# A change to a kernel

A Trainium2 kernel in raw Bass. Each change is traced through the code before it is run; then its result is given, and at the end why.

## The inputs

From the reference program:

~~~python
kernel_name = 'mk_gps_d1_gnn_r8_4ab911'
~~~

The reference program's inputs, by name, type and shape:

~~~text
x: float32 [1250, 1024]
src: int32 [20000]
dst: int32 [20000]
L0_gnn_W: float32 [1024, 1024]
L0_gnn_a: float32 [1, 2048]
L0_mix_proj_mat: float32 [64, 128]
L0_mix_wq: float32 [1024, 1024]
L0_mix_bq: float32 [1024]
L0_mix_wk: float32 [1024, 1024]
L0_mix_bk: float32 [1024]
L0_mix_wv: float32 [1024, 1024]
L0_mix_bv: float32 [1024]
L0_mix_wo: float32 [1024, 1024]
L0_mix_bo: float32 [1024]
L0_mix_ln1_g: float32 [1024]
L0_mix_ln1_b: float32 [1024]
L0_mix_w1: float32 [1024, 512]
L0_mix_b1: float32 [512]
L0_mix_w2: float32 [512, 1024]
L0_mix_b2: float32 [1024]
L0_mix_ln2_g: float32 [1024]
L0_mix_ln2_b: float32 [1024]
L0_ffn_w_gate: float32 [512, 1024]
L0_ffn_w_up: float32 [512, 1024]
L0_ffn_w_down: float32 [1024, 512]
~~~

## The kernel

This version passes the check below. Parts that the changes do not touch are left out, as marked.

~~~python
from contextlib import ExitStack
import concourse.bass as bass
from concourse import mybir
ALU = mybir.AluOpType
ACT = mybir.ActivationFunctionType
AX = mybir.AxisListType
F32 = mybir.dt.float32
F32R = mybir.dt.float32r
BF16 = mybir.dt.bfloat16
FP16 = mybir.dt.float16
I32 = mybir.dt.int32
U16 = mybir.dt.uint16
N, D = 1250, 1024
# ... lines 14 to 23 left out
HEADS, DH, KMAP = 16, 64, 128
# ... lines 25 to 29 left out
MAGIC = 12582912.0
# ... lines 31 to 37 left out
class Core:
# ... lines 39 to 51 left out
    def wait_x(self, engine, i, slot):
        engine.wait_ge(self.x_loaded[slot], self.x_base + MOVED + MOVED // 2 * (i - slot))
# ... lines 54 to 67 left out
    def wo_lo(self, dve, k):
        hi, lo = self.wo_parts(k)
        dve.wait_ge(self.wo_hi_ready, k + 1)
        dve.tensor_tensor(lo, self.raw[:, k % RAW, :], f32(hi), ALU.subtract).then_inc(self.wo_lo_ready, 1)
# ... lines 72 to 74 left out
    def attention_lo(self, dve, i):
        dve.wait_ge(self.at_hi_ready, i + 1)
        dve.tensor_tensor(self.at_lo[i % 2][:], self.at_in[:, i % 2], f32(self.at_hi[i % 2][:]), ALU.subtract).then_inc(self.at_lo_ready, 1)
    def passed(self, engine):
        engine.sem_inc(self.waits_passed, 1)
# ... lines 80 to 90 left out
def count_and_second_norm(core):
    nc, inp = core.nc, core.inp
    x2_hi, x2_lo = core.x2_hi, core.x2_lo
    with ExitStack() as ctx:
# ... lines 95 to 156 left out
        def groups_of(engine, t, registers):
            engine.reg_load(list(registers), span_i[0:1, :, t:t + 1].rearrange("p a t -> p (a t)"))
            return (engine.snap(registers[0], min_val=0, max_val=CHUNKS - 1), engine.snap(registers[1], min_val=1, max_val=CHUNKS))
# ... lines 160 to 178 left out
        def _(pool):
# ... lines 180 to 196 left out
            def inverse_root(at, mean_sq, rstd):
                pool.tensor_tensor(rstd[:], mean_sq[:], minus_half[:], ALU.pow).then_inc(s_rstd, 1)
                pool.wait_ge(s_rstd, at + 1)
                for n in range(2):
# ... lines 201 to 204 left out
                    pool.tensor_scalar(core.tmp[:], core.root[:], -0.5, 1.5, ALU.mult, ALU.add).then_inc(s_rstd, 1)
# ... lines 206 to 209 left out
            pool.tensor_scalar(core.var[:], core.var[:], 1.0 / D, 0.0, ALU.mult, ALU.add).then_inc(s_rstd, 1)
            pool.wait_ge(s_rstd, 1)
            pool.tensor_scalar(mean_sq[:], core.var[:], LN_EPS, 0.0, ALU.add, ALU.add).then_inc(s_rstd, 1)
# ... lines 213 to 219 left out
            pool.tensor_scalar(var2[:], var2[:], LN_EPS, 0.0, ALU.add, ALU.add).then_inc(s_rstd, 1)
# ... lines 221 to 225 left out
        def _(act):
            def first_stats(i):
                col = slice(i, i + 1)
# ... lines 229 to 236 left out
            def keep_counts(t):
# ... lines 238 to 240 left out
                for n, (a, w) in enumerate(THIRDS):
                    last = act.activation(kept(t)[:, a:a + w], p_cnt[0:T, t % 2, n, 0:w], ACT.Copy)
                last.then_inc(s_kept, 1)
            def normalise(i):
                col = slice(i, i + 1)
# ... lines 246 to 279 left out
        def _(dve):
# ... lines 281 to 307 left out
            chain(dve.tensor_scalar(span[:, 0:1], span[:, 0:1], float(CHUNKS), float(CHUNKS - 1), ALU.add, ALU.min))
            chain(dve.tensor_scalar(hit[:, 2], tab[:, 2], float(CHUNKS + 1), None, ALU.add))
            chain(dve.tensor_tensor(hit[:, 1], hit[:, 0], hit[:, 2], ALU.mult))
            chain(dve.tensor_reduce(span[:, 2:3], hit[:, 1], AX.X, ALU.max))
            chain(dve.tensor_scalar(span[:, 3:4], span[:, 0:1], 1.0, None, ALU.add))
# ... lines 313 to 317 left out
            def keep_lo(i):
                dve.wait_ge(s_hi, i + 1)
                cols = slice(i * T, (i + 1) * T)
                dve.tensor_tensor(x2_lo[:, :, cols], x2[:, i % 2], f32(x2_hi[:, :, cols]), ALU.subtract).then_inc(s_lo, 1)
            with dve.register("chunks_done") as done, dve.register("first_chunk") as r0, dve.register("past_chunk") as r1:
# ... lines 323 to 346 left out
                dve.tensor_tensor(core.mix_lo[VALUE][:], core.mix_in[VALUE][:], f32(core.mix_hi[VALUE][:]),
                                  ALU.subtract).then_inc(core.mix_lo_ready[VALUE], 1)
        @block.tensor
        def _(pe):
# ... lines 351 to 381 left out
            with pe.register("chunks_done") as done, pe.register("first_chunk") as r0, pe.register("past_chunk") as r1:
                pe.reg_mov(done, 0)
                def count_tile(t):
                    if t >= 2:
                        pe.wait_ge(s_kept, t - 1)
                    for n, (a, w) in enumerate(THIRDS):
                        pe.matmul(p_cnt[0:T, t % 2, n, 0:w], zeros[:], zero_rows[:, 0:w], start=True, stop=False)
                    first, past = groups_of(pe, t, (r0, r1))
                    with pe.Fori(first, past, HOT):
                        before = pe.snap(done, min_val=0, max_val=NT * (CHUNKS + HOT))
                        for j in range(HOT):
                            pe.wait_ge(s_hot, before + j + 1)
                            for n, (a, w) in enumerate(THIRDS):
# ... lines 395 to 397 left out
                    for n, (a, w) in enumerate(THIRDS):
# ... lines 399 to 407 left out
def node_features(core):
# ... lines 409 to 413 left out
    with ExitStack() as ctx:
# ... lines 415 to 454 left out
        def piece(n):
            which, part = divmod(n, 4)
            weight = inp[("L0_ffn_w_gate", "L0_ffn_w_up", "L0_ffn_w_down")[which]]
            rows = D * 128 // weight.shape[1]
            return weight[part * rows:(part + 1) * rows, :].rearrange("(a p) n -> p a n", p=128)
# ... lines 460 to 469 left out
        def _(pool):
            def load_piece(n):
                pool.dma_start(in_slot(n), piece(n % PIECES)).then_inc(s_f[n % 2], 16)
            def store_piece(n):
                pool.wait_ge(s_wk, n + 1)
                which, part = divmod(n, 4)
                pool.dma_start(core.ternary_dram[which][:, part * D:(part + 1) * D], turned[:, n % 2, :]).then_inc(s_tst[n % 2], 16)
# ... lines 477 to 496 left out
        def _(act):
            def normalise(i):
                core.wait_x(act, i, i % 2)
                col = slice(i, i + 1)
# ... lines 501 to 536 left out
        def _(dve):
            def keep_xt_lo(i):
                dve.wait_ge(s_thi, i + 1)
                dve.tensor_tensor(xt_lo[i % 2].rearrange("p (a k) t -> p a (k t)", a=2), p_tr[:, :, 0:4 * T],
                                  f32(xt_hi[i % 2]).rearrange("p (a k) t -> p a (k t)", a=2),
                                  ALU.subtract).then_inc(s_tlo, 1)
            def keep_h(i):
                dve.wait_ge(s_hhi, i + 1)
                dve.tensor_tensor(h_lo[:, i:i + 1, 0:D].rearrange("p a (b n) -> p (a b) n", b=2), p_h[0:T, i % 2],
                                  f32(h_hi[:, i:i + 1, 0:D]).rearrange("p a (b n) -> p (a b) n", b=2), ALU.subtract)
                for n, dot in enumerate((core.al, core.ar)):
# ... lines 548 to 554 left out
            def ternary_piece(n):
# ... lines 556 to 564 left out
                dve.tensor_tensor(ternary[:, n % 3, :], ternary[:, n % 3, :], below[:], ALU.subtract).then_inc(s_tern, 1)
            keep_xt_lo(0)
            dve.wait_ge(s_a, MOVED)
            for i in range(1, NT + 1):
                if i < NT:
                    keep_xt_lo(i)
                if i == 5:
                    dve.wait_ge(s_tot, 1)
                    dve.tensor_reduce(w_scale[:], p_tot[:, 0:PIECES].rearrange("p (w q) -> p w q", w=3), AX.X, ALU.add).then_inc(s_sc, 1)
# ... lines 574 to 582 left out
        def _(pe):
# ... lines 584 to 591 left out
            def products(i):
# ... lines 593 to 596 left out
                for n in range(2):
                    if n < len(turns):
                        turn(turns[n])
                    cols = slice(n * 512, (n + 1) * 512)
                    for k in range(K8):
                        for m, (left, right) in enumerate(((xt_lo, w_hi), (xt_hi, w_lo), (xt_hi, w_hi))):
                            last = pe.matmul(p_h[0:T, i % 2, n, :], left[i % 2][:, k, :], right[:, k, cols],
# ... lines 604 to 625 left out
def attend_over_edges(core):
# ... lines 627 to 629 left out
    with ExitStack() as ctx:
# ... lines 631 to 695 left out
        def _(pool):
            def weights_lo(i):
                pool.wait_ge(s_ahi, parts_of(i))
                pool.tensor_tensor(a_lo[:, i % 2], z[:, i % 2], f32(a_hi[:, i % 2]), ALU.subtract).then_inc(s_alo, 1)
            def add_b2(i):
                core.wait_x(pool, i, i % 2)
                pool.tensor_tensor(x_in[:, i % 2, :], x_in[:, i % 2, :], b2[:], ALU.add).then_inc(s_xb, 1)
            def add_x(i):
# ... lines 704 to 707 left out
                pool.tensor_tensor(gnn[:, i % 2, :], high[:].rearrange("p a n -> p (a n)")[:, 0:D], x_in[:, i % 2, :],
                                   ALU.add).then_inc(s_gnn, 1)
# ... lines 710 to 759 left out
        def _(dve):
            def scores(n):
# ... lines 762 to 767 left out
                dve.tensor_tensor(here, al_all[:, i * T:(i + 1) * T].rearrange("p (a s) -> p a s", a=1).to_broadcast([T, w, T]),
                                  core.ar[:, first:past].rearrange("p (d a) -> p d a", a=1).to_broadcast([T, w, T]),
                                  ALU.add).then_inc(s_z, 1)
# ... lines 771 to 778 left out
            def first_weights_lo(n):
                i, first, past = PARTS[n]
                dve.wait_ge(s_ahi, n + 1)
                dve.tensor_tensor(a_lo[:, i, first:past], z[:, i, first:past], f32(a_hi[:, i, first:past]),
                                  ALU.subtract).then_inc(s_alo, 1)
            def elu_parts(i):
                dve.wait_ge(s_o, i + 1)
                dve.wait_ge(s_hp, i)
                dve.tensor_scalar(rsum[:, 0:1], p_o[0:T, i % 2, 2, D - 2 * H_COLS:D - 2 * H_COLS + 1], GNN_EPS, None,
                                  ALU.add).then_inc(s_rs, 1)
# ... lines 789 to 792 left out
            def elu_sum(i):
                dve.wait_ge(s_em, i + 1)
                dve.wait_ge(s_hp, i + 1)
                dve.scalar_tensor_tensor(high[:], low[:], -1.0, high[:], ALU.add, ALU.add).then_inc(s_elu, 1)
# ... lines 797 to 813 left out
        def _(pe):
# ... lines 815 to 821 left out
            def products(part):
                i, first, past = PARTS[part]
                pe.wait_ge(s_alo, part + 1)
# ... lines 825 to 827 left out
                for n in range(3):
                    cols = slice(n * H_COLS, (n + 1) * H_COLS)
                    for d in range(first, past):
                        for m, (left, right) in enumerate(((a_lo, h_hi), (a_hi, h_lo), (a_hi, h_hi))):
                            last = pe.matmul(p_o[0:T, i % 2, n, 0:H_COLS], left[:, i % 2, d, :], right[:, d, cols],
# ... lines 833 to 835 left out
            for part in range(len(PARTS)):
                if part == 2:
                    pe.wait_ge(s_alk, 2)
                products(part)
VALUE, KEY, QUERY = 0, 1, 2
MIX_WEIGHTS = ["L0_mix_wv", "L0_mix_wk", "L0_mix_wq"]
COLUMNS = ["L0_mix_ln1_g", "L0_mix_ln1_b", "L0_mix_bk", "L0_mix_bv", "L0_mix_bq", "L0_mix_ln2_g", "L0_mix_ln2_b",
           "L0_mix_b1"]
COLUMN_AT = {name: slice(n * K8, n * K8 + (FF // 128 if name == "L0_mix_b1" else K8)) for n, name in enumerate(COLUMNS)}
COLUMN_COUNT = COLUMN_AT["L0_mix_b1"].stop
STEPS = 5
CHUNK = 2 * T
V_GROUPS = [(0, 3), (3, 3), (6, 4)]
def linear_attention(core):
    nc, inp = core.nc, core.inp
    x2_hi, x2_lo = core.x2_hi, core.x2_lo
    with ExitStack() as ctx:
        def sb(name, shape, dt=F32):
            return ctx.enter_context(nc.sbuf_tensor(name, shape, dt))
        def ps(name, shape):
            return ctx.enter_context(nc.psum_tensor(name, shape, F32))
        w_in, w_hi, w_lo = core.mix_in, core.mix_hi, core.mix_lo
        gnn_w_in, gnn_w_hi, gnn_w_lo = w_in, core.w_hi, core.w_lo
        bias = [core.cols[:, COLUMN_AT[f"L0_mix_b{n}"]] for n in "vkq"]
        proj = sb("proj", [128, 2, KMAP])
        proj_hi = sb("proj_hi", [128, 2, KMAP], F32R)
        proj_lo = sb("proj_lo", [128, 2, KMAP], F32R)
        half_pi = sb("half_pi", [128, 1])
        k_hi = sb("k_hi", [128, N], F32R)
        k_lo = sb("k_lo", [128, N], F32R)
        q_hi = sb("q_hi", [128, N], F32R)
        q_lo = sb("q_lo", [128, N], F32R)
        v_t = sb("v_t", [128, N])
        v_hi = sb("v_hi", [T, NT, 128], F32R)
        v_lo = sb("v_lo", [T, NT, 128], F32R)
        whole = sb("whole_turns", [128, 2, 512])
        part = sb("part_turn", [128, 2, 512])
        away = whole
        cs = sb("cos_sin", [128, 2, 1024])
        cs_hi = sb("cos_sin_hi", [128, 2, 1024], F32R)
        cs_lo = sb("cos_sin_lo", [128, 2, 1024], F32R)
        kv_t = sb("kv_t", [128, 4, 128])
        kv_hi = sb("kv_hi", [128, 4, 128], F32R)
        kv_lo = sb("kv_lo", [128, 4, 128], F32R)
        attn_t = core.attn_t
        p_w = ps("p_w", [128, 3, 512])
        p_p = ps("p_p", [128, 2, 512])
        p_kv = ps("p_kv", [128, 512])
        p_at = ps("p_at", [128, 512])
        p_tr = ps("p_tr5", [128, 4, 128])
        s_w, s_whi, s_wlo = core.mix_loaded, core.mix_hi_ready, core.mix_lo_ready
        s_zero = core.sem("zeros_written5")
        s_proj = core.sem("projection_loaded")
        s_prep = core.sem("projection_step")
        s_prod = core.sem("third_product_done")
        s_kqhi = core.sem("key_or_query_hi_kept")
        s_klo = core.sem("keys_kept")
        s_qlo = core.sem("queries_kept")
        s_vt = core.sem("values_kept")
        s_tr = core.sem("transposes_done5")
        s_trhi = core.sem("transposed_hi_kept")
        s_trlo = core.sem("transposed_kept")
        s_p = core.sem("phases_in_psum")
        s_whole = core.sem("whole_turns_ready")
        s_part = core.sem("part_turns_ready")
        s_away = core.sem("part_turns_abs_ready")
        s_cs = core.sem("cos_sin_ready")
        s_cshi = core.sem("cos_sin_hi_ready")
        s_cslo = [core.sem(f"cos_sin_lo_ready{i}") for i in range(2)]
        s_added = core.sem("step_added_to_kv")
        s_kvt = core.sem("kv_copied")
        s_at = core.sem("attention_in_psum")
        s_atk = core.sem("attention_kept")
        s_st = core.attention_stored
        s_gw = [core.sem(f"gnn_w_loaded{i}") for i in range(3)]
        s_gwhi = core.sem("gnn_w_hi_ready")
        s_gwlo = core.sem("gnn_w_lo_ready")
        block = ctx.enter_context(nc.Block())
        def done(j, k):
            return 2 * STEPS * j + k + 1
        def slot_free(engine, sem, j, k):
# ... lines 917 to 922 stand in the diff
            return buf[0:T, slot].rearrange("p (i h c m) -> p i h c m", i=2, h=2, c=2)
        def step_view(buf, k, c):
            if k < STEPS:
                return buf[0:T, k % 2].rearrange("p (i c m) -> p i c m", i=4, c=2)[:, :, c, :]
            return buf[:, k % 2, 0:4 * CHUNK].rearrange("p (h c t) -> p h c t", h=2, c=2)[:, :, c, :]
        def flat(buf, k):
            return buf[0:T, k % 2, 0:512] if k < STEPS else buf[:, k % 2, 0:2 * CHUNK]
        def rows(buf, k):
            if k < STEPS:
                return flat(buf, k).rearrange("p (i m) -> p i m", i=4)
            return flat(buf, k).rearrange("p (h t) -> p h t", h=2)
        def full(buf, k):
            return buf[0:T, k % 2, :] if k < STEPS else buf[:, k % 2, 0:4 * CHUNK]
        @block.sync
        def _(sp):
            sp.wait_ge(s_zero, 1)
            for h in range(2):
                sp.dma_start(proj[h * DH:(h + 1) * DH, h, :], inp["L0_mix_proj_mat"]).then_inc(s_proj, 16)
            for p in range(2):
                sp.wait_ge(core.counts_stored[p], MOVED * NT // 2)
                core.load_x(sp, p, p)
            def store(j):
                sp.wait_ge(s_atk, STEPS * j + STEPS)
                sp.dma_start(core.attn_dram[bass.ds(j * 128, 128), :], attn_t[:]).then_inc(s_st, 16)
            with sp.Fori(0, PAIRS - 1) as j:
                for which in (KEY, VALUE, QUERY):
                    sp.wait_ge(s_wlo[which], j + 1)
                    core.load_mix(sp, which, j + 1)
                store(j)
            for k in range(K8):
                if k < 3:
                    sp.wait_ge(s_wlo[k], PAIRS)
                else:
                    sp.wait_ge(s_gwlo, k - 2)
                sp.dma_start(gnn_w_in[k % 3][:].rearrange("p k n -> p (k n)"), inp["L0_gnn_W"][k * 128:(k + 1) * 128, :]
                             ).then_inc(s_gw[k % 3], 16)
            store(PAIRS - 1)
        @block.gpsimd
        def _(pool):
            pool.memset(proj[:], 0.0).then_inc(s_zero, 1)
            pool.memset(half_pi[:], HALF_PI).then_inc(s_zero, 1)
            pool.memset(f32(kv_hi[:]), 0.0).then_inc(s_zero, 1)
            pool.memset(f32(kv_lo[:]), 0.0).then_inc(s_zero, 1)
            def split_lo(which, j):
                pool.wait_ge(s_whi[which], j + 1)
                pool.tensor_tensor(w_lo[which][:], w_in[which][:], f32(w_hi[which][:]), ALU.subtract).then_inc(s_wlo[which], 1)
            def keep_lo(j, k):
                pool.wait_ge(s_cshi, done(j, k))
                pool.tensor_tensor(full(cs_lo, k), full(cs, k), f32(full(cs_hi, k)), ALU.subtract).then_inc(s_cslo[0], 1)
            pool.wait_ge(s_proj, 32)
            pool.tensor_scalar(proj[:], proj[:], 1.0 / (DH ** 0.5 * 2 * 3.141592653589793), None, ALU.mult).then_inc(s_prep, 1)
            pool.wait_ge(s_prep, 1)
            pool.tensor_copy(proj_hi[:], proj[:]).then_inc(s_prep, 1)
            pool.wait_ge(s_prep, 2)
            pool.tensor_tensor(proj_lo[:], proj[:], f32(proj_hi[:]), ALU.subtract).then_inc(s_prep, 1)
            def pair(j, more):
                keep_lo(j, 0)
                if more:
                    split_lo(KEY, j + 1)
                keep_lo(j, 2)
                if more:
                    split_lo(VALUE, j + 1)
                keep_lo(j, 4)
                if more:
                    split_lo(QUERY, j + 1)
                keep_lo(j, 6)
                keep_lo(j, 8)
            with pool.Fori(0, PAIRS - 1) as j:
                pair(j, True)
            pair(PAIRS - 1, False)
        @block.scalar
        def _(act):
            def split_hi(which, j):
                act.wait_ge(s_w[which], 16 * j + 16)
                act.activation(w_hi[which][:], w_in[which][:], ACT.Copy).then_inc(s_whi[which], 1)
            def keep_run(which, j, n):
                a, w = THIRDS[n]
                act.wait_ge(s_prod, 9 * j + 3 * which + n + 1)
                core.passed(act)
                out = (v_t, k_hi, q_hi)[which]
# ... lines 1003 to 1008 left out
            def keep_kv(j):
                act.wait_ge(s_tr, 4 * j + 4)
                for h in range(2):
                    last = act.activation(kv_hi[:, 2 * h:2 * h + 2, h * DH:(h + 1) * DH],
                                          p_tr[:, 2 * h:2 * h + 2, h * DH:(h + 1) * DH], ACT.Copy, scale=1.0 / KMAP)
                last.then_inc(s_trhi, 1)
            def cos_sin(j, k):
                act.wait_ge(s_part, done(j, k))
                if not (isinstance(j, int) and j == 0 and k < 2):
                    act.wait_ge(s_cslo[k % 2], lo_done(j, k) - 1)
                act.activation(step_view(cs, k, 1), rows(part, k), ACT.Sin, scale=TWO_PI)
                act.wait_ge(s_away, done(j, k))
                act.activation(step_view(cs, k, 0), rows(away, k), ACT.Sin, scale=TWO_PI,
                               bias=half_pi[0:T if k < STEPS else 128, :]).then_inc(s_cs, 1)
                act.wait_ge(s_cs, done(j, k))
                if k < 2:
                    if not (isinstance(j, int) and j == 0):
                        act.wait_ge(s_at, STEPS * j + k - 1)
                elif k < STEPS + 2:
                    act.wait_ge(s_added, STEPS * j + k - 1)
                else:
                    act.wait_ge(s_at, STEPS * j + k - 1 - STEPS)
# ... lines 1031 to 1036 left out
            def keep_attention(j, c):
                act.wait_ge(s_at, STEPS * j + c + 1)
                act.activation(attn_t[:, c * CHUNK:(c + 1) * CHUNK], p_at[:, 0:CHUNK], ACT.Copy).then_inc(s_atk, 1)
# ... lines 1040 to 1048 left out
            def pair(j, more):
                keep_run(QUERY, j, 0)
                if more:
                    split_hi(KEY, j + 1)
                cos_sin(j, 2)
                keep_run(QUERY, j, 1)
                if more:
                    split_hi(VALUE, j + 1)
                cos_sin(j, 3)
                keep_run(QUERY, j, 2)
                cos_sin(j, 4)
                if more:
                    keep_run(VALUE, j + 1, 0)
                    split_hi(QUERY, j + 1)
                cos_sin(j, 5)
                if more:
                    keep_run(VALUE, j + 1, 1)
                cos_sin(j, 6)
                if not more:
                    gnn_w_high(0)
                keep_kv(j)
                if more:
                    keep_run(VALUE, j + 1, 2)
                act.wait_ge(s_st, 16 * j)
                keep_attention(j, 0)
                cos_sin(j, 7)
                if more:
                    keep_run(KEY, j + 1, 0)
                    keep_v(j + 1, 0)
                else:
                    gnn_w_high(1)
                    gnn_w_high(2)
                keep_attention(j, 1)
                cos_sin(j, 8)
                if more:
                    keep_run(KEY, j + 1, 1)
                    keep_v(j + 1, 1)
                else:
                    gnn_w_high(3)
                    gnn_w_high(4)
                keep_attention(j, 2)
                cos_sin(j, 9)
                if more:
                    keep_v(j + 1, 2)
                else:
                    gnn_w_high(5)
                keep_attention(j, 3)
                if more:
                    cos_sin(j + 1, 0)
                    keep_run(KEY, j + 1, 2)
                else:
                    gnn_w_high(6)
                keep_attention(j, 4)
                if more:
                    cos_sin(j + 1, 1)
                else:
                    gnn_w_high(7)
            with act.Fori(0, PAIRS - 1) as j:
                pair(j, True)
            pair(PAIRS - 1, False)
        @block.vector
        def _(dve):
            def keep_run(which, j, n):
                a, w = THIRDS[n]
                dve.wait_ge(s_kqhi, 6 * j + (3 if which == QUERY else 0) + n + 1)
                hi, lo, s = (k_hi, k_lo, s_klo) if which == KEY else (q_hi, q_lo, s_qlo)
                dve.scalar_tensor_tensor(lo[:, a:a + w], p_w[:, n, 0:w], bias[which][:, bass.ds(j, 1)], f32(hi[:, a:a + w]),
                                         ALU.add, ALU.subtract).then_inc(s, 1)
            def keep_v(j, group):
                first, count = V_GROUPS[group]
                dve.wait_ge(s_trhi, 4 * j + group + 1)
                dve.tensor_tensor(v_lo[:, first:first + count, :], p_tr[0:T, 0:count, :],
                                  f32(v_hi[:, first:first + count, :]), ALU.subtract).then_inc(s_trlo, 1)
            def keep_kv(j):
                dve.wait_ge(s_trhi, 4 * j + 4)
                for h in range(2):
                    block_h = (slice(None), slice(2 * h, 2 * h + 2), slice(h * DH, (h + 1) * DH))
                    last = dve.scalar_tensor_tensor(kv_lo[block_h], p_tr[block_h], 1.0 / KMAP, f32(kv_hi[block_h]),
                                                    ALU.mult, ALU.subtract)
                last.then_inc(s_trlo, 1)
# ... lines 1129 to 1137 stand in the diff
                dve.wait_ge(s_cshi, done(j, k))
                dve.tensor_tensor(full(cs_lo, k), full(cs, k), f32(full(cs_hi, k)), ALU.subtract).then_inc(s_cslo[1], 1)
            def gnn_w_low(k):
                dve.wait_ge(s_gwhi, k + 1)
                dve.tensor_tensor(gnn_w_lo[:, k, :], gnn_w_in[k % 3][:].rearrange("p k n -> p (k n)"), f32(gnn_w_hi[:, k, :]),
                                  ALU.subtract).then_inc(s_gwlo, 1)
            def copy_kv(j):
                dve.wait_ge(s_added, STEPS * (j + 1))
                dve.tensor_copy(kv_t[:], p_kv[:].rearrange("p (b m) -> p b m", b=4)).then_inc(s_kvt, 1)
            for which in (KEY, QUERY):
                dve.wait_ge(s_whi[which], 1)
                dve.tensor_tensor(w_lo[which][:], w_in[which][:], f32(w_hi[which][:]), ALU.subtract).then_inc(s_wlo[which], 1)
            for n in range(3):
                keep_run(KEY, 0, n)
            dve.wait_ge(s_zero, 4)
            for group in range(3):
                keep_v(0, group)
            phases(0, 0)
            phases(0, 1)
            def pair(j, more):
                keep_run(QUERY, j, 0)
                keep_lo(j, 1)
                phases(j, 2)
                keep_run(QUERY, j, 1)
                phases(j, 3)
                keep_run(QUERY, j, 2)
                keep_lo(j, 3)
                phases(j, 4)
                phases(j, 5)
                phases(j, 6)
                copy_kv(j)
                keep_lo(j, 5)
                keep_kv(j)
                phases(j, 7)
                if more:
                    keep_run(KEY, j + 1, 0)
                    keep_v(j + 1, 0)
                else:
                    gnn_w_low(0)
                keep_lo(j, 7)
                phases(j, 8)
                if more:
                    keep_run(KEY, j + 1, 1)
                    keep_v(j + 1, 1)
                else:
                    gnn_w_low(1)
                    gnn_w_low(2)
                phases(j, 9)
                if more:
                    keep_v(j + 1, 2)
                else:
                    gnn_w_low(3)
                    gnn_w_low(4)
                keep_lo(j, 9)
                if more:
                    phases(j + 1, 0)
                    keep_run(KEY, j + 1, 2)
                    phases(j + 1, 1)
                else:
                    for k in range(5, K8):
                        gnn_w_low(k)
            with dve.Fori(0, PAIRS - 1) as j:
                pair(j, True)
            pair(PAIRS - 1, False)
        @block.tensor
        def _(pe):
            def product(which, j, n, first=0, past=K8):
                a, w = THIRDS[n]
                if first == 0:
                    pe.wait_ge(s_wlo[which], j + 1)
                for k in range(first, past):
                    for m, (left, right) in enumerate(((w_lo, x2_hi), (w_hi, x2_lo), (w_hi, x2_hi))):
                        last = pe.matmul(p_w[:, n, 0:w], left[which][:, k, :], right[:, k, a:a + w],
                                         start=(k == 0 and m == 0), stop=(k == K8 - 1 and m == 2))
                if past == K8:
                    last.then_inc(s_prod, 1)
            def value_run(j, n, first=0, past=K8):
                if first == 0:
                    pe.wait_ge(s_qlo, 3 * j - 2 + n)
                product(VALUE, j, n, first, past)
            def key_run(j, n, first=0, past=K8):
                if first == 0:
                    pe.wait_ge(s_vt, 3 * j + n + 1)
                product(KEY, j, n, first, past)
            def query_run(j, n):
                pe.wait_ge(s_klo, 3 * j + n + 1)
                product(QUERY, j, n)
            def transpose_v(j, group):
                first, count = V_GROUPS[group]
                pe.wait_ge(s_vt, 3 * j + group + 1)
                pe.wait_ge(s_trlo, 4 * j + group)
                for i in range(count):
                    tile = slice((first + i) * T, (first + i + 1) * T)
                    last = pe.transpose(p_tr[0:T, i, :], v_t[:, tile], core.ident[:])
                last.then_inc(s_tr, 1)
            def transpose_kv(j):
                pe.wait_ge(s_kvt, j + 1)
                pe.wait_ge(s_trlo, 4 * j + 3)
                for b in range(4):
                    last = pe.transpose(p_tr[:, b, :], kv_t[:, b, :], core.ident[:])
# ... lines 1238 to 1244 stand in the diff
                        last = pe.matmul(p_p[0:T, k % 2, i * 256:(i + 1) * 256], left[:, tile], right[:].rearrange("p h m -> p (h m)"),
                                         start=(m == 0), stop=(m == 2))
                last.then_inc(s_p, 1)
# ... lines 1248 to 1258 stand in the diff
                    pe.wait_ge(s_kvt, j)
                pe.wait_ge(s_trlo, 4 * j + (1, 2, 2, 3, 3)[k])
                pe.wait_ge(s_cslo[k % 2], lo_done(j, k))
                hi, lo = keys_view(cs_hi, k % 2), keys_view(cs_lo, k % 2)
                for i in range(2):
                    for m, (left, right) in enumerate(((v_lo, hi), (v_hi, lo), (v_hi, hi))):
                        last = pe.matmul(p_kv[:], left[:, 2 * k + i, :], right[:, i].rearrange("p h c m -> p (h c m)"),
                                         start=(k == 0 and i == 0 and m == 0), stop=(k == STEPS - 1 and i == 1 and m == 2))
                last.then_inc(s_added, 1)
            def attend(j, k):
                c = k - STEPS
                pe.wait_ge(s_trlo, 4 * j + 4)
                pe.wait_ge(s_cslo[k % 2], lo_done(j, k))
                pe.wait_ge(s_atk, STEPS * j + c)
                for b in range(4):
                    cols = slice(b * CHUNK, (b + 1) * CHUNK)
                    for m, (left, right) in enumerate(((kv_lo, cs_hi), (kv_hi, cs_lo), (kv_hi, cs_hi))):
                        last = pe.matmul(p_at[:, 0:CHUNK], left[:, b, :], right[:, k % 2, cols],
                                         start=(b == 0 and m == 0), stop=(b == 3 and m == 2))
                last.then_inc(s_at, 1)
            for n in range(3):
                product(VALUE, 0, n)
            for n in range(3):
                key_run(0, n)
            for group in range(3):
                transpose_v(0, group)
            pe.wait_ge(s_prep, 3)
            key_phases(0, 0)
            key_phases(0, 1)
            def pair(j, more):
                half = K8 // 2
                for k in range(3):
                    query_run(j, k)
                    accumulate_kv(j, k)
                    if k + 2 < STEPS:
                        key_phases(j, k + 2)
                for k in range(3, STEPS):
                    if more:
                        value_run(j + 1, k - 3)
                    accumulate_kv(j, k)
                    query_phases(j, k + 2)
                if more:
                    value_run(j + 1, 2, 0, half)
                transpose_kv(j)
                if more:
                    value_run(j + 1, 2, half, K8)
                attend(j, 5)
                query_phases(j, 7)
                if more:
                    key_run(j + 1, 0)
                    transpose_v(j + 1, 0)
                attend(j, 6)
                query_phases(j, 8)
                if more:
                    key_run(j + 1, 1)
                    transpose_v(j + 1, 1)
                attend(j, 7)
                query_phases(j, 9)
                if more:
                    key_run(j + 1, 2, 0, half)
                    transpose_v(j + 1, 2)
                attend(j, 8)
                if more:
                    key_phases(j + 1, 0)
                    key_run(j + 1, 2, half, K8)
                attend(j, 9)
                if more:
                    key_phases(j + 1, 1)
            with pe.Fori(0, PAIRS - 1) as j:
                pair(j, True)
            pair(PAIRS - 1, False)
def project_attention(core):
    nc, inp, x1 = core.nc, core.inp, core.rows
    W1_PARTS = K8 // 2
    F4 = FF // 128
    g2, b2c = core.cols[:, COLUMN_AT["L0_mix_ln2_g"]], core.cols[:, COLUMN_AT["L0_mix_ln2_b"]]
    b1c = core.cols[:, COLUMN_AT["L0_mix_b1"]]
    with ExitStack() as ctx:
        def sb(name, shape, dt=F32):
            return ctx.enter_context(nc.sbuf_tensor(name, shape, dt))
        raw, at_in = core.raw, core.at_in
        w_rest = sb("wo_rest", [128, 2, K8 - 1, D], F32R)
        core.wo_parts = lambda k: (core.wo_first[:, 0], core.wo_first[:, 1]) if k == 0 else (w_rest[:, 0, k - 1], w_rest[:, 1, k - 1])
# ... lines 1342 to 1402 left out
        def _(act):
# ... lines 1404 to 1415 left out
            def stats(i):
                col = slice(i, i + 1)
# ... lines 1418 to 1444 left out
        def _(pool):
            def add_bias(i):
                pool.wait_ge(s_xn, i + 1)
                pool.tensor_tensor(xn[:, i % 2], xn[:, i % 2], bo[:], ALU.add).then_inc(s_xb, 1)
            pool.wait_ge(s_elu, 1)
            pool.tensor_tensor(gnn, high.rearrange("p a n -> p (a n)")[:, 0:D], x_in[:, LAST % 2, :], ALU.add).then_inc(s_gnn, 1)
# ... lines 1451 to 1461 left out
        def _(dve):
            def add(i):
# ... lines 1464 to 1469 left out
                dve.scalar_tensor_tensor(x1[:, i, :].rearrange("p (b n) -> p b n", b=2), p_o[i % 2][0:T], 1.0,
                                         xn[:, i % 2].rearrange("p (b n) -> p b n", b=2), ALU.mult, ALU.add,
# ... lines 1472 to 1477 left out
            dve.tensor_scalar(rsum[:, 0:1], p_last[0:T, 2, D - 2 * H_COLS:D - 2 * H_COLS + 1], GNN_EPS, None, ALU.add).then_inc(s_rs, 1)
# ... lines 1479 to 1484 left out
            dve.scalar_tensor_tensor(high, low, -1.0, high, ALU.add, ALU.add).then_inc(s_elu, 1)
            add(0)
            for k in range(K8):
                dve.wait_ge(s_whi, k + 1)
                dve.scalar_tensor_tensor(core.w1_lo[:, k, :], w1_raw(k), g2[:, k:k + 1], f32(core.w1_hi[:, k, :]), ALU.mult,
                                         ALU.subtract).then_inc(s_wlo, 1)
            dve.wait_ge(s_c, 1)
            dve.tensor_tensor(core.c1[:], p_c, b1c, ALU.add).then_inc(s_ck, 1)
            for i in range(2, NT):
                core.attention_lo(dve, i)
                add(i - 1)
            add(NT - 1)
        @block.tensor
        def _(pe):
            def products(i, first=False):
# ... lines 1500 to 1502 left out
                for k in range(K8):
# ... lines 1504 to 1506 left out
                    for m, (left, right) in enumerate(((at_lo, hi), (at_hi, lo), (at_hi, hi))):
                        for n in range(2):
                            last = pe.matmul(p_o[i % 2][0:T, n, :], left[i % 2][:, k, :], right[:, n * 512:(n + 1) * 512],
# ... lines 1510 to 1530 left out
def row_rstd(core, pool, s_step, at, i, small):
    col = slice(i, i + 1)
    var, rough, square = small[:, 0:1], small[:, 1:2], small[:, 2:3]
    pool.wait_ge(s_step, at)
    pool.tensor_scalar(var, core.var[:, col], 1.0 / D, LN_EPS, ALU.mult, ALU.add).then_inc(s_step, 1)
# ... lines 1536 to 1540 left out
    pool.tensor_scalar(square, square, -0.5, 1.5, ALU.mult, ALU.add).then_inc(s_step, 1)
# ... lines 1542 to 1545 left out
def feed_forward_and_quantised(core):
# ... lines 1547 to 1550 left out
    with ExitStack() as ctx:
# ... lines 1552 to 1629 left out
        def _(sp):
# ... lines 1631 to 1641 left out
            for n, w in enumerate((w_gate, w_up, w_down)):
# ... lines 1643 to 1662 left out
        def _(act):
# ... lines 1664 to 1686 left out
            def squares(i, s_stat, at):
                col = slice(i, i + 1)
# ... lines 1689 to 1705 left out
            def round_x(i):
# ... lines 1707 to 1709 left out
                act.activation(xq[:, i % 2], z8[0:T, i % 2], ACT.Copy, bias=-MAGIC).then_inc(s_xq, 1)
# ... lines 1711 to 1719 left out
            def round_hidden(i):
# ... lines 1721 to 1723 left out
                act.activation(hq[:, i % 2], hid8[:], ACT.Copy, bias=-MAGIC).then_inc(s_hq, 1)
# ... lines 1725 to 1799 left out
        def _(dve):
            def split_lo(n):
                dve.wait_ge(s_whi, n + 1)
                dve.tensor_tensor(w2_lo[:, n, :], w_in[:, n % 2, :], f32(w2_hi[:, n, :]), ALU.subtract).then_inc(s_wlo, 1)
            def keep_zt(i):
                dve.wait_ge(s_thi, i + 1)
                cols = slice((i % 2) * T, (i % 2 + 1) * T)
                dve.tensor_tensor(zt_lo[:, :, cols].rearrange("p (a k) t -> p a k t", a=2),
                                  (first_z[i] if i < 2 else p_t)[:, :, 0:4 * T].rearrange("p a (k t) -> p a k t", k=4),
                                  f32(zt_hi[:, :, cols]).rearrange("p (a k) t -> p a k t", a=2), ALU.subtract).then_inc(s_tlo, 1)
            def hidden_halves(c, f):
# ... lines 1811 to 1814 left out
                dve.tensor_tensor(hid_lo[:, f], hid[:, f], f32(hid_hi[:, f]), ALU.subtract).then_inc(s_hlo, 1)
            def residual(i):
# ... lines 1817 to 1819 left out
                dve.tensor_tensor(rows[:, i, :], rows[:, i, :], gnn_in[:, i % 2], ALU.add).then_inc(s_xg, 1)
            def add(i):
# ... lines 1822 to 1824 left out
                dve.scalar_tensor_tensor(row, p_a[i % 2][0:T], 1.0, row, ALU.mult, ALU.add,
# ... lines 1826 to 1835 left out
            def scale_x(i):
# ... lines 1837 to 1840 left out
                dve.tensor_scalar(values, values, most[:, 2:3], MAGIC, ALU.mult, ALU.add).then_inc(s_lift, 1)
            def hidden8(i):
# ... lines 1843 to 1848 left out
                dve.tensor_scalar(hid8[:], hid8[:], most2[:, 2:3], MAGIC, ALU.mult, ALU.add).then_inc(s_lift2, 1)
            def result(i):
                dve.wait_ge(s_d, i + 1)
                row = rows[:, i, :].rearrange("p (b n) -> p b n", b=2)
                dve.scalar_tensor_tensor(row, p_a[i % 2][0:T], factor[:, i, 2:3], row, ALU.mult, ALU.add).then_inc(s_out, 1)
# ... lines 1854 to 1856 left out
            for c in range(CH):
# ... lines 1858 to 1880 left out
                add(2 * c)
# ... lines 1882 to 1884 left out
                add(2 * c + 1)
# ... lines 1886 to 1901 left out
        def _(pe):
# ... lines 1903 to 1911 left out
            def hidden(c, f):
# ... lines 1913 to 1918 left out
                for k in range(K8):
                    for m, (left, right) in enumerate(((w1_lo, zt_hi), (w1_hi, zt_lo), (w1_hi, zt_hi))):
                        last = pe.matmul(p_1[:, f % 2, 0:2 * T], left[:, k, f * 128:(f + 1) * 128], right[:, k, :],
                                         start=(k == 0 and m == 0), stop=(k == K8 - 1 and m == 2))
                last.then_inc(s_1, 1)
            def outer(i, n):
# ... lines 1925 to 1931 left out
                tile = slice((i % 2) * T, (i % 2 + 1) * T)
                for f in range(F4):
                    for m, (left, right) in enumerate(((hid_lo, w2_hi), (hid_hi, w2_lo), (hid_hi, w2_hi))):
                        last = pe.matmul(p_a[i % 2][0:T, n, :], left[:, f, tile], right[:, f, n * 512:(n + 1) * 512],
# ... lines 1936 to 1946 left out
            def gate_up(i):
# ... lines 1948 to 1954 left out
                for n, w in enumerate((w_gate, w_up)):
# ... lines 1956 to 2019 left out
def gps_layer_kernel(nc, inputs, out):
    with ExitStack() as stack:
        core = Core(nc, stack, inputs, out)
        core.ident = core.keep("ident", [128, 128], F32)
        core.ident_ready = core.sem("ident_ready")
        core.mean = core.keep("row_sums", [T, NT], F32)
        core.negmean = core.keep("neg_means", [T, NT], F32)
        core.var = core.keep("variances", [T, NT], F32)
        core.root = core.keep("roots", [T, NT], F32)
        core.tmp = core.keep("first_rstd", [T, NT], F32)
        core.rstd = core.keep("rstd", [T, NT], F32)
        core.rstd2 = core.keep("rstd2", [T, NT], F32)
        core.ln_scale = core.keep("ln_scale", [T, NT], F32)
        core.ln_shift = core.keep("ln_shift", [T, NT], F32)
        core.xn_shift = core.keep("xn_shift", [T, NT], F32)
        core.gnn_dram = nc.dram_tensor("gnn_dram", (NT, T, D), F32).ap()
        core.counts_dram = nc.dram_tensor("counts_dram", (NT, T, NT, T), U16).ap()
        core.attn_dram = nc.dram_tensor("attn_dram", (D, N), F32).ap()
        core.ternary_dram = [nc.dram_tensor(f"ternary_dram{n}", (128, FF * D // 128), BF16).ap() for n in range(3)]
        core.ident_b = core.keep("ident_b", [128, 128], BF16)
        core.minus_half = core.keep("minus_half", [T, NT], F32)
        core.c1 = core.keep("hidden_bias", [128, FF // 128], F32)
        core.w_mean = core.keep("w_mean", [128, 3], F32)
        core.al = core.keep("al", [T, NT], F32)
        core.ar = core.keep("ar", [T, NT], F32)
        core.vectors = core.keep("vectors", [COLUMN_COUNT, 128], F32)
        core.vectors_loaded = core.sem("vectors_loaded")
        core.cols = core.keep("columns", [128, COLUMN_COUNT], F32)
        core.counts_stored = [nc.alloc_semaphore(name=f"counts_stored{i}") for i in range(2)]
        core.gnn_stored = [nc.alloc_semaphore(name=f"gnn_stored{i}") for i in range(2)]
        core.attention_stored = nc.alloc_semaphore(name="attention_stored")
        core.attention_loaded = [nc.alloc_semaphore(name=f"attention_loaded{i}") for i in range(2)]
        core.raw_loaded = [nc.alloc_semaphore(name=f"raw_loaded{i}") for i in range(RAW)]
        core.wo_hi_ready, core.wo_lo_ready, core.at_hi_ready, core.at_lo_ready, core.last_attended, core.first_transposed = (
            nc.alloc_semaphore(name=name) for name in ("wo_hi_ready", "wo_lo_ready", "at_hi_ready", "at_lo_ready",
                                                       "last_tile_attended", "first_z7_transposed"))
        core.mix_loaded, core.mix_hi_ready, core.mix_lo_ready = (
            [nc.alloc_semaphore(name=f"{what}_{n}") for n in "vkq"] for what in ("weights_loaded", "weights_hi", "weights_lo"))
        with ExitStack() as gnn:
            core.attn_t = gnn.enter_context(nc.sbuf_tensor("attn_t", [128, N], F32, side="right"))
            with nc.sbuf_tensor("x2", [128, 2 * K8 * N], F32R) as x2:
# ... lines 2061 to 2063 left out
                with ExitStack() as pairs:
                    core.mix_in, core.mix_hi, core.mix_lo = (
                        [pairs.enter_context(nc.sbuf_tensor(f"mix_{part}_{n}", [128, K8, 128], dt)) for n in "vkq"]
                        for part, dt in (("in", F32), ("hi", F32R), ("lo", F32R)))
# ... lines 2068 to 2070 left out
                core.h_hi = gnn.enter_context(nc.sbuf_tensor("h_hi", [T, NT, H_EXT], F32R, side="right"))
                core.h_lo = gnn.enter_context(nc.sbuf_tensor("h_lo", [T, NT, H_EXT], F32R, side="right"))
# ... lines 2073 to 2085 left out
        core.rows = core.stack.enter_context(nc.sbuf_tensor("rows", [T, NT, D], F32, side="right"))
        core.w1_hi = stack.enter_context(nc.sbuf_tensor("w1_hi", [128, K8, FF], F32R, side="right"))
        core.w1_lo = stack.enter_context(nc.sbuf_tensor("w1_lo", [128, K8, FF], F32R, side="right"))
# ... lines 2089 to 2111 left out
~~~

## The check

Each version is built for the chip and then run in the instruction-level simulator with its race detector on. The run must end, and the outputs must be finite and agree with the reference within bounds. A version can fail by a data race, a semaphore race, a deadlock, NaN or inf, wrong values, a read of memory that it has not written, or a refusal by the build. The simulator fills memory that was never written with NaN and refuses most reads of bytes that still belong to an earlier tile. The race detector takes semaphore waits and drains, with what follows from them, as order. Queue order serves between TensorE's matmuls and transposes, except in the row-tile case below; on another engine it does not order a compute instruction's write after an earlier compute instruction's read, whatever the distance. It also counts as data races, when nothing orders them, two engines on one PSUM bank and 32-partition quadrant, reads included; two matmuls from different row tiles of one tiling mode into one bank and quadrant; and two Pool instructions in which different Q7 cores both read or both write the same 16 partitions, the cores being counted from each operand's start partition. A wait on an engine's compute instruction covers its earlier compute instructions. Most reads of SBUF or PSUM bytes last written under another tensor's name are refused, padding included.

## Change 1, to the kernel above

~~~diff
--- before.py
+++ after.py
@@ -917,6 +917,14 @@
             if isinstance(j, int) and j == 0 and k < 2:
                 return
             engine.wait_ge(sem, 2 * STEPS * j + k - 1)
+        def phases_read(engine, j, k):
+            if k >= STEPS or k == 0:
+                if not (isinstance(j, int) and j == 0 and k == 0):
+                    engine.wait_ge(s_part, 2 * STEPS * j + k)
+            else:
+                slot_free(engine, s_part, j, k)
+        def phase_rows(k):
+            return flat(p_p, k) if k < STEPS else p_p[:, :, 0:CHUNK]
         def lo_done(j, k):
             return STEPS * j + k // 2 + 1
         def keys_view(buf, slot):
@@ -1129,9 +1137,10 @@
             def phases(j, k):
                 dve.wait_ge(s_p, done(j, k))
                 slot_free(dve, s_cs, j, k)
-                dve.tensor_scalar(flat(whole, k), flat(p_p, k), MAGIC, -MAGIC, ALU.add, ALU.add).then_inc(s_whole, 1)
+                whole_at, part_at = (flat(buf, k) if k < STEPS else flat(buf, k).rearrange("p (h t) -> p h t", h=2) for buf in (whole, part))
+                dve.tensor_scalar(whole_at, phase_rows(k), MAGIC, -MAGIC, ALU.add, ALU.add).then_inc(s_whole, 1)
                 dve.wait_ge(s_whole, done(j, k))
-                dve.tensor_tensor(flat(part, k), flat(p_p, k), flat(whole, k), ALU.subtract).then_inc(s_part, 1)
+                dve.tensor_tensor(part_at, phase_rows(k), whole_at, ALU.subtract).then_inc(s_part, 1)
                 dve.wait_ge(s_part, done(j, k))
                 dve.scalar_tensor_tensor(flat(away, k), flat(part, k), -1.0, flat(part, k), ALU.mult, ALU.min).then_inc(s_away, 1)
             def keep_lo(j, k):
@@ -1238,7 +1247,7 @@
                 last.then_inc(s_tr, 1)
             def key_phases(j, k):
                 pe.wait_ge(s_klo, 3 * j + (2 * T * (k + 1) - 1) // 417 + 1)
-                slot_free(pe, s_part, j, k)
+                phases_read(pe, j, k)
                 for i in range(2):
                     tile = slice((2 * k + i) * T, (2 * k + i + 1) * T)
                     for m, (left, right) in enumerate(((k_lo, proj_hi), (k_hi, proj_lo), (k_hi, proj_hi))):
@@ -1248,11 +1257,12 @@
             def query_phases(j, k):
                 c = k - STEPS
                 pe.wait_ge(s_qlo, 3 * j + (CHUNK * (c + 1) - 1) // 417 + 1)
-                slot_free(pe, s_part, j, k)
-                for h in range(2):
-                    for m, (left, right) in enumerate(((proj_lo, q_hi), (proj_hi, q_lo), (proj_hi, q_hi))):
-                        last = pe.matmul(p_p[:, k % 2, h * CHUNK:(h + 1) * CHUNK], left[:, h, :], right[:, c * CHUNK:(c + 1) * CHUNK],
-                                         start=(m == 0), stop=(m == 2))
+                phases_read(pe, j, k)
+                for m, (left, right) in enumerate(((proj_lo, q_hi), (proj_hi, q_lo), (proj_hi, q_hi))):
+                    for h in range(2):
+                        head = slice(h * DH, (h + 1) * DH)
+                        last = pe.matmul(p_p[:, h, 0:CHUNK], left[head, h, :], right[head, c * CHUNK:(c + 1) * CHUNK],
+                                         start=(m == 0), stop=(m == 2), tile_position=(h * DH, 0))
                 last.then_inc(s_p, 1)
             def accumulate_kv(j, k):
                 if k == 0:
~~~

### Trace

1. The diff, hunk by hunk.
- Hunk 1 adds `phases_read`, a wait on `s_part`, and `phase_rows(k)`, which gives `flat(p_p, k)` for key steps and `p_p[:, :, 0:CHUNK]` (both banks) for query steps.
- Hunk 2: the VectorE `phases` reads `phase_rows(k)`; `whole` and `part` are viewed as `p h t` for k ≥ 5.
- Hunk 3: `key_phases` calls `phases_read` in place of `slot_free`.
- Hunk 4: `query_phases` calls `phases_read`, loops m outside and h inside, writes `p_p[:, h, 0:CHUNK]`, contracts over 64 partitions and passes `tile_position=(h * DH, 0)`.

2. Constants. `THIRDS` and `T` are left out. `v_hi` is `[T, NT, 128]`, `V_GROUPS` covers 10 tiles and N = 1250, so T = 125 and CHUNK = 250. `p_p` is `[128, 2, 512]` fp32, 2 KiB per index of dim 1, two banks if it starts on a bank. PSUM: `p_w` 3 banks, `p_p` 2, `p_kv`, `p_at`, `p_tr` 1 each, total 8. Every size is a whole number of banks and the sum fills PSUM, so each tensor starts on a bank boundary. Call the banks of `p_p` P0 and P1.

3. Who uses which bank now. Key step k writes bank `k % 2` only (partitions 0:125, columns 0:512). Query steps 5 to 9 write P0 (h=0) and P1 (h=1), columns 0:250, 128 partitions. VectorE is the only printed reader: the `whole` op and the `part` op. `s_part` is incremented by the second, reaching `done(j, k)` = 10j+k+1. A wait on it covers the earlier `whole` op.

4. Does TensorE overwrite a bank that VectorE still reads? PE order in a pair: key 2, 3, 4, query 5, 6, 7, 8, 9, key (j+1,0), key (j+1,1).
- (0,0): no wait. (0,1): `slot_free` returns. Banks P0 and P1, first use.
- k=2,3,4: `slot_free` waits 10j+k−1 = done(j,k−2). For j=0, k=2: s_part ≥ 1, step 0 read of P0 finished. Step k−1 is in the other bank.
- k=5: waits 10j+5 = done(j,4). For j=0: ≥ 5, so reads of step 3 (P1) and step 4 (P0) are finished.
- k=6..9: waits done(j,k−1); j=3, k=8: ≥ 38 = done(3,7).
- (j+1,0): waits 10(j+1) = done(j,9), the last query read of both banks; j=0 gives 10.
- (j+1,1): `slot_free` waits 10(j+1)+0, again done(j,9). It writes P1 while VectorE may read step (j+1,0) in P0 only.
Inside `Fori`, `j` and `j + 1` are not ints, so the waits are emitted. In the last pair, called with an int `PAIRS - 1`, k runs 2..9 with the same formulas. Each write is behind the last read of its bank.

5. Does VectorE read before the write, or beside a later one? `dve.wait_ge(s_p, done(j, k))` precedes the reads; `last.then_inc(s_p, 1)` sits on the m=2, h=1 matmul. The Trainium skill, TensorE: Matmul & The Clock Gate, states that matmuls start and end in program order also across tiles, so one increment on the last is sound; the check says a wait covers the earlier instructions. While VectorE reads query step k, step k+1 is held by `s_part ≥ done(j,k)`. While it reads key step 4 in P0, step 5 is held likewise. No overlap remains.

6. Row tiles. The two heads run in row tiles (0,0) and (64,0), each 64 rows by 128 columns. The Trainium skill, PSUM — Partial Sum Buffer, warns that different row tiles must not write one bank and quadrant at once. Within a step h=0 goes only to P0 and h=1 only to P1. Across steps the mapping is the same, so P0 always receives tile (0,0) and P1 tile (64,0). Could a query matmul from tile (64,0) meet a full-array key matmul in P1? Key step 3 → `s_p` → VectorE → `s_part` ≥ done(j,4) → query 5: a semaphore chain. Query 9 → `s_p` → `phases(j, 9)` → `s_part` ≥ 10(j+1) → key (j+1,0) and (j+1,1): a chain too. The neighbouring full-array matmuls (`attend`, `accumulate_kv`, `product`) target `p_at`, `p_kv`, `p_w`, other banks.

7. Accumulation groups interleave: order (m0,h0), (m0,h1), (m1,h0), and so on. `start=(m == 0)` fires once per bank. The start of h=1 clears the written-bits of P1 only, so the open group in P0 keeps its bits and m=1, 2 add. Both groups close at m=2.

8. Operands. `left[head, h, :]` is `proj_hi`/`proj_lo` partitions h·64 to h·64+63, shape [64,128]; `right[head, ...]` is [64,250] from the same start partition; output [128,250] from partition 0. The tile position's row 0 or 64 equals the operands' start partition, column 0 the output's. Whether float32r is accepted with a 64-row tile position, the Trainium skill does not say; the printed lines show no rule broken, and this stays a residual build risk. `proj_hi` is written whole before `pe.wait_ge(s_prep, 3)`; `q_hi`, `q_lo` by the unchanged `s_qlo` wait.

9. Values. `proj` is memset to 0, then `proj[h * DH:(h + 1) * DH, h, :]` is loaded. The old contraction over 128 rows added zeros from the other head; the new one drops those rows. The sums are equal up to zero terms.

10. Layout on VectorE. For k ≥ 5 the input is [128,2,250] with a 512-element step to the next bank; every element was written by step k under the name `p_p`. `whole_at` is `buf[:, k % 2, 0:500]` as [128,2,250], so head h lands at columns 250h onward, as the old `h * CHUNK` placement gave. The `away` op and `rows(part, k)` read that same flat region. One PSUM input per instruction. The skill's Advanced Engine Details page says trn2 can read several PSUM banks in one instruction. SBUF slot waits (`slot_free(dve, s_cs, ...)`) are unchanged.

11. Can the tighter waits deadlock? Each needs `phases(j, k−1)` done without later PE work.
- query 5 needs `phases(j,4)`; before it VectorE does `keep_run(QUERY, j, 2)` (query_run 2, earlier on PE), `keep_lo(j, 3)` and needs `cos_sin(j,2)`. PE's `accumulate_kv(j,3)`, just before, already needs `keep_lo(j,3)`. `cos_sin(j,3)` waits `s_added` ≥ 5j+2, accumulate 1, issued. Satisfied.
- query 6 needs `phases(j,5)`: `s_p` from query 5, `s_cs` done(j,3). Satisfied.
- query 7 follows `attend(j,5)`, which needs `keep_kv`, after `phases(j,6)` on VectorE.
- query 8 follows `attend(j,6)`; `phases(j,7)` needs query 7 and `cos_sin(j,5)`, both earlier.
- query 9 follows `attend(j,7)` (`keep_lo(j,7)`); `phases(j,8)` is next on VectorE, needing query 8 and `cos_sin(j,6)`.
- key (j+1,0) needs `phases(j,9)`: before it `keep_run(KEY, j+1, 1)` and `keep_v(j+1,1)` need `key_run`, `transpose_v` issued before `attend(j,7)`. On ScalarE these follow `cos_sin(j,8)`, whose `s_at` wait 5j+2 is `attend(j,6)`. `s_cs` done(j,7) is earlier still.
No cycle appears. Lines 1003–1008 and 1031–1048 are left out and unchanged. `s_part` has one incrementer, so each wait value is met by one instruction.

12. Weighing. No race, deadlock or value fault was found. The riskiest new access is query step 5 writing P0 while VectorE may read key step 4; `engine.wait_ge(s_part, 2 * STEPS * j + k)` closes it, and the same line closes step (j+1,0). The residual doubt is the build's handling of float32r in row tiles. The forecast is a pass.

Verdict before the run: it passes the check (chance of passing: 80 in 100).

### Result

The version passed the check. It also gave the right result on a Trainium2 chip.

## Why change 1 passed

A near version failed with a data race:

~~~text
PsumBankConflict: PSUM bank conflict (core 0): PE WRITE(p_p) and the earlier PE WRITE(p_p) both use PSUM bank 4, partitions 0-31, and nothing orders them: the earlier instruction is PE instruction #998 and engine PE is only synchronized with PE instructions through #953. PSUM collision: two Tensor Engine matmuls from different row tiles (stationary operands at SBUF partitions 0 and 64, tiling mode 64x128) write the same PSUM bank quadrant (partitions 0-127 and 0-127) without ordering. The PE array runs different row tiles of one tiling mode concurrently; on trn2 this is NRT error 1004 (PSUM_COLLISION) at 4 or more fp32 columns per matmul and silently wrong sums at 1-2 columns.
[cut]
~~~

From that version to this one (the hunks that bear on the fault; one other is left out):

~~~diff
--- before.py
+++ after.py
@@ -918,4 +918,12 @@
                 return
             engine.wait_ge(sem, 2 * STEPS * j + k - 1)
+        def phases_read(engine, j, k):
+            if k >= STEPS or k == 0:
+                if not (isinstance(j, int) and j == 0 and k == 0):
+                    engine.wait_ge(s_part, 2 * STEPS * j + k)
+            else:
+                slot_free(engine, s_part, j, k)
+        def phase_rows(k):
+            return flat(p_p, k) if k < STEPS else p_p[:, :, 0:CHUNK]
         def lo_done(j, k):
             return STEPS * j + k // 2 + 1
@@ -1239,5 +1248,5 @@
             def key_phases(j, k):
                 pe.wait_ge(s_klo, 3 * j + (2 * T * (k + 1) - 1) // 417 + 1)
-                slot_free(pe, s_part, j, k)
+                phases_read(pe, j, k)
                 for i in range(2):
                     tile = slice((2 * k + i) * T, (2 * k + i + 1) * T)
@@ -1249,9 +1258,9 @@
                 c = k - STEPS
                 pe.wait_ge(s_qlo, 3 * j + (CHUNK * (c + 1) - 1) // 417 + 1)
-                slot_free(pe, s_part, j, k)
-                for h in range(2):
-                    for m, (left, right) in enumerate(((proj_lo, q_hi), (proj_hi, q_lo), (proj_hi, q_hi))):
-                        hd = slice(h * DH, (h + 1) * DH)
-                        last = pe.matmul(p_p[:, k % 2, h * CHUNK:(h + 1) * CHUNK], left[hd, h, :], right[hd, c * CHUNK:(c + 1) * CHUNK],
+                phases_read(pe, j, k)
+                for m, (left, right) in enumerate(((proj_lo, q_hi), (proj_hi, q_lo), (proj_hi, q_hi))):
+                    for h in range(2):
+                        head = slice(h * DH, (h + 1) * DH)
+                        last = pe.matmul(p_p[:, h, 0:CHUNK], left[head, h, :], right[head, c * CHUNK:(c + 1) * CHUNK],
                                          start=(m == 0), stop=(m == 2), tile_position=(h * DH, 0))
                 last.then_inc(s_p, 1)
~~~

The break point is the output slice of the row-tiled query matmuls. The deciding rule is stated by the message and by the check: matmuls from different row tiles of one tiling mode must not write one bank and quadrant unordered, and queue order does not order them.

The near version had `tile_position=(h * DH, 0)` but wrote `p_p[:, k % 2, h * CHUNK:(h + 1) * CHUNK]`. Both heads landed in one bank, at columns 0:250 and 250:500 on all 128 partitions, with no wait between them. The message names stationary operands at partitions 0 and 64, mode 64x128, bank 4. That is likely `p_p[:, 1]` at k = 5, h=0 against h=1. The starting kernel has the same slice, but its matmuls use all 128 rows without a tile position, so queue order protected it.

This version writes `p_p[:, h, 0:CHUNK]`, one bank per row tile. A query step now fills both banks, so it must wait for VectorE's read of the step just before. `engine.wait_ge(s_part, 2 * STEPS * j + k)` equals `done(j, k - 1)`, and `done(j - 1, 9)` for k = 0. No run of the new layout with the old `slot_free` wait is shown, so the need for the tighter wait rests on the count alone. The chip run gave the right result.

The trace in hindsight. The forecast was right. Step 6 decided it ("h=0 goes only to P0 and h=1 only to P1"), with the wait counts of step 4, which recount correctly. Step 12 ranked the VectorE read as riskiest; the near run failed on step 6's hazard.

One false detail, step 11: "1031–1048 are left out". `keep_attention` is printed inside that range.

Step 2 inferred T = 125 and the bank alignment; the message's bank 4 fits `p_w` in banks 0 to 2 and `p_p` in 3 and 4. Step 11 rested on left-out ScalarE lines. The build and the chip run settle step 8's doubt on float32r in 64-row tiles for these shapes, and the run's end settles step 11.

To carry over. When a change adds `tile_position` row tiles of one tiling mode, check that each row tile writes its own PSUM bank or quadrant, or is ordered by a wait or an explicit drain; disjoint columns are not enough. If a step then occupies both banks of a two-slot buffer, recount the slot-free wait against the step just before.
